# A change to a kernel

A Trainium2 kernel in raw Bass. Each change is traced through the code before it is run; then its result is given, and at the end why.

## The inputs

From the reference program:

~~~python
kernel_name = 'mk_adaln_d1_jaxref_r8_ba6dca'
_drawn_inputs = setup_inputs
def setup_inputs(seed: int=0):
    np.random.seed(seed)
    _w = jnp.asarray
    def _L0_attn_setup():
        import jax, jax.numpy as jnp
        import numpy as np
        DIM = 256
        HIDDEN = 256
        HEADS = 4
        HD = HIDDEN // HEADS
        EPS = 1e-06
        BATCH = 4
        SEQ = 256
        key = jax.random.key(seed)
        k0, k1, k2, k3 = jax.random.split(key, 4)
        s = 0.02
        x = jax.random.normal(k0, (BATCH, SEQ, DIM), dtype=jnp.float32)
        W_in = jax.random.normal(k1, (HIDDEN, DIM), dtype=jnp.float32) * s
        W_gate = jax.random.normal(k2, (4 * HIDDEN, HIDDEN), dtype=jnp.float32) * s
        b_gate = jnp.zeros((4 * HIDDEN,), dtype=jnp.float32)
        rms_w = jnp.ones((HD,), dtype=jnp.float32)
        W_out = jax.random.normal(k3, (DIM, HIDDEN), dtype=jnp.float32) * s
        return {'x': x, 'W_in': W_in, 'W_gate': W_gate, 'b_gate': b_gate, 'rms_w': rms_w, 'W_out': W_out}
    _L0_attn_in = _L0_attn_setup()
    def _L0_ffn_setup():
        import jax, jax.numpy as jnp
        import numpy as np
        H, I, E, TOP_K = (256, 176, 16, 6)
        IS = 352
        NORM_TOPK_PROB = False
        def _silu_and_mul(gate_up):
            d = gate_up.shape[-1] // 2
            g, u = (gate_up[..., :d], gate_up[..., d:])
            return jax.nn.silu(g) * u
        key = jax.random.key(seed)
        ks = jax.random.split(key, 6)
        s = 0.02
        return {'x': jax.random.normal(ks[0], (1, 256, H), jnp.float32), 'gate_w': jax.random.normal(ks[1], (E, H), jnp.float32) * s, 'w1': jax.random.normal(ks[2], (E, 2 * I, H), jnp.float32) * s, 'w2': jax.random.normal(ks[3], (E, H, I), jnp.float32) * s, 'shared_w1': jax.random.normal(ks[4], (2 * IS, H), jnp.float32) * s, 'shared_w2': jax.random.normal(ks[5], (H, IS), jnp.float32) * s}
    _L0_ffn_in = _L0_ffn_setup()
    _L0_c = _w((lambda *s: np.random.randn(*s).astype(np.float32) * 0.05)(4, 256))
    _L0_wmod = _w((lambda *s: np.random.randn(*s).astype(np.float32) * 0.05)(256, 6 * 256) * 256 ** (-0.5))
    _d = {'L0_attn_x': _L0_attn_in['x'], 'L0_attn_W_in': _L0_attn_in['W_in'], 'L0_attn_W_gate': _L0_attn_in['W_gate'], 'L0_attn_b_gate': _L0_attn_in['b_gate'], 'L0_attn_rms_w': _L0_attn_in['rms_w'], 'L0_attn_W_out': _L0_attn_in['W_out'], 'L0_ffn_gate_w': _L0_ffn_in['gate_w'], 'L0_ffn_w1': _L0_ffn_in['w1'], 'L0_ffn_w2': _L0_ffn_in['w2'], 'L0_ffn_shared_w1': _L0_ffn_in['shared_w1'], 'L0_ffn_shared_w2': _L0_ffn_in['shared_w2'], 'L0_c': _L0_c, 'L0_wmod': _L0_wmod}
    _x0 = _d['L0_attn_x']
    _d['L0_attn_x'] = jax.random.normal(jax.random.fold_in(jax.random.key(seed), 1), (4, 512, 256), dtype=_x0.dtype)
    del _x0
    return _d
def setup_inputs(seed=0):
    import zlib
    import numpy as np
    out = dict(_drawn_inputs(seed))
    spreads = {'L0_attn_b_gate': (0.0, 0.321), 'L0_attn_rms_w': (1.0, 0.6)}
    factors = {'L0_attn_W_in': 4.051,
     'L0_attn_W_gate': 3.961,
     'L0_ffn_gate_w': 8.0,
     'L0_ffn_w1': 8.0,
     'L0_ffn_w2': 8.0,
     'L0_ffn_shared_w1': 8.0,
     'L0_ffn_shared_w2': 8.0}
    for name, (base, spread) in spreads.items():
        noise = np.random.default_rng([zlib.crc32(name.encode()), seed]).standard_normal(out[name].shape)
        drawn = base * np.exp(spread * noise) if base else spread * noise
        out[name] = jnp.asarray(drawn.astype(out[name].dtype))
    for name, factor in factors.items():
        out[name] = (out[name] * factor).astype(out[name].dtype)
    return out
~~~

## The kernel

This version passes the check below. Parts that the changes do not touch are left out, as marked.

~~~python
from contextlib import ExitStack
import numpy as np
import concourse.bass as bass
from concourse import mybir
F32 = mybir.dt.float32
F32R = mybir.dt.float32r
I32 = mybir.dt.int32
ALU = mybir.AluOpType
ACT = mybir.ActivationFunctionType
AX = mybir.AxisListType
P = 128
BATCH, SEQ, DIM = 4, 512, 256
HEADS, HEAD_DIM = 4, 64
EXPERTS, EXPERT_HIDDEN, TOP_K = 16, 176, 6
SHARED_HIDDEN = 352
LN_EPS, RMS_EPS, GATE_FLOOR = 1e-5, 1e-6, 0.25
KT = DIM // P
TT = SEQ // P
GATE_C, GATE_I, GATE_F, GATE_O = range(4)
REFERENCE_GATES = (3, 0, 1, 2)
HEADS_PER_TILE = P // HEAD_DIM
SHARED_SLOTS = -(-SHARED_HIDDEN // P)
ROUTED_SLOTS = EXPERTS * EXPERT_HIDDEN // P
SLOTS = SHARED_SLOTS + ROUTED_SLOTS
UP_COLS = KT * 2 * P
SLOT_COLS = UP_COLS + DIM
SHIFT_A, SCALE_A, GAIN_A, SHIFT_B, SCALE_B, GAIN_B = range(6)
MODS = 6
MAX8 = 8
BIG_PROB = 2.0
RSQRT_SEED = float(0x5F3759DF)
DOWN_LAG = 2
ROUTING_RING = 4
DOWN_RING = 4
X_RING = 3
STAGING_SLOT = SLOTS - KT * (MODS + 4) * DIM // SLOT_COLS - 1
class Engine:
    def __init__(self, counts):
        self.steps, self.counts, self.waited = [], counts, {}
    def wait(self, *marks):
        for sem, value in marks:
            if self.waited.get(id(sem), 0) < value:
                self.waited[id(sem)] = value
                self.steps.append(lambda e, s=sem, v=value: e.wait_ge(s, v))
    def do(self, step, sem=None, by=1):
        if sem is None:
            self.steps.append(step)
            return None
        self.counts[id(sem)] = self.counts.get(id(sem), 0) + by
        self.steps.append(lambda e: step(e).then_inc(sem, by))
        return (sem, self.counts[id(sem)])
    def play(self, e):
        for step in self.steps:
            step(e)
def adaln_program(nc, x_in, w_in, w_gate_t, b_gate, rms_w, w_out_t, router_t, shared_w, routed_w,
                  cond_t, w_mod, out):
    ctx = ExitStack()
    with ctx:
        def sb(name, shape, dt=F32):
            return ctx.enter_context(nc.sbuf_tensor(name, shape, dt))
        def sem(name):
            return ctx.enter_context(nc.semaphore(name))
        routing_dram = nc.dram_tensor("routing_dram", [BATCH, EXPERTS, SEQ], F32, kind="Internal").ap()
# ... lines 64 to 77 left out
        mod = sb("mod", [P, MODS, KT, BATCH])
# ... lines 79 to 81 left out
        h_hi = [sb(f"h_hi{i}", [P, KT, SEQ], F32R) for i in range(2)]
        h_lo = [sb(f"h_lo{i}", [P, KT, SEQ], F32R) for i in range(2)]
# ... lines 84 to 88 left out
        h_full = gate_i
# ... lines 90 to 102 left out
        ln_in = sb("ln_in", [P, TT])
        ln_seed = sb("ln_seed", [P, TT], I32)
        ln_y = sb("ln_y", [P, TT], I32)
        ln_t = sb("ln_t", [P, TT])
        NORMS = KT * TT * HEADS_PER_TILE
        rms_in = sb("rms_in", [P, NORMS])
        rms_seed = sb("rms_seed", [P, NORMS], I32)
        rms_y = sb("rms_y", [P, NORMS], I32)
        rms_t = sb("rms_t", [P, NORMS])
# ... lines 112 to 116 left out
        PADDED = EXPERTS + MAX8 - TOP_K
# ... lines 118 to 130 left out
        def bank(name):
            return ctx.enter_context(nc.psum_tensor(name, [P, SEQ], F32))
        pre = [bank(f"pre{i}") for i in range(2)]
# ... lines 134 to 137 left out
        sp, pe, act, dve, pool = (Engine(counts) for _ in range(5))
# ... lines 139 to 141 left out
        W_PARTS = [(0, 1), (1, 3), (3, 7), (7, 12), (12, STAGING_SLOT), (STAGING_SLOT, SLOTS)]
# ... lines 143 to 146 left out
        s_const, s_setup_act, s_setup_dve, s_setup_pe = (sem(n) for n in (
            "s_const", "s_setup_act", "s_setup_dve", "s_setup_pe"))
        s_prep_pe, s_prep_act, s_prep_dve, s_prep_pool = (sem(n) for n in (
            "s_prep_pe", "s_prep_act", "s_prep_dve", "s_prep_pool"))
# ... lines 151 to 153 left out
        s_tanh, s_silu, s_routed, s_act, s_act_hi, s_act_lo = (sem(n) for n in (
            "s_tanh", "s_silu", "s_routed", "s_act", "s_act_hi", "s_act_lo"))
        def split_products(dst, pairs, sem_=None):
            last, n = None, 0
            for (a_hi, a_lo), (b_hi, b_lo) in pairs:
                for a, b in ((a_hi, b_hi), (a_hi, b_lo), (a_lo, b_hi)):
                    n += 1
                    first, end = n == 1, n == 3 * len(pairs)
                    last = pe.do(lambda e, a=a, b=b, f=first, l=end: e.matmul(dst, a, b, start=f, stop=l),
                                 sem_ if end else None)
            return last
        def load(queue, dst, src, sem_):
            return queue.do(lambda e: e.dma_start(dst, src), sem_, 16)
        x_in_rows = x_in.rearrange("b (t p) d -> b p t d", p=P)
# ... lines 168 to 170 left out
        FIRST_MODS = (SCALE_A + 1) * DIM
# ... lines 172 to 182 left out
        def load_slots(i):
            a, b = W_PARTS[i]
            src = shared_w[:, a:b, :] if b <= SHARED_SLOTS else routed_w[:, a - SHARED_SLOTS:b - SHARED_SLOTS, :]
            mark = load(sp, w_slots[:, a:b, :], src, s_w[i])
            for s in range(a, b):
                w_loaded[s] = mark
        for i in range(2):
            load_slots(i)
        x_loaded[1] = load(sp, x_rows[1][:, :, :], x_in_rows[1], s_x[1])
        for i in range(2, len(W_PARTS) - 1):
            load_slots(i)
        x_loaded[2] = load(sp, x_rows[2][:, :, :], x_in_rows[2], s_x[2])
        pool.do(lambda e: e.memset(ident[:, :], 0.0), s_const)
        pool.do(lambda e: e.memset(head_mean[:, :], 0.0), s_const)
        zeroed = pool.do(lambda e: e.memset(probs[:, :, EXPERTS:PADDED], BIG_PROB), s_const)
        pool.wait(zeroed)
        consts_in = pool.do(lambda e: e.affine_select(out=ident[:, :], in_=ident[:, :], compare_op=ALU.not_equal, fill=1.0,
                                          base=0, pattern=[[-1, P]], channel_multiplier=1), s_const)
        for h in range(HEADS_PER_TILE):
            pool.wait(consts_in)
            consts_in = pool.do(lambda e, h=h: e.memset(
                head_mean[h * HEAD_DIM:(h + 1) * HEAD_DIM, h:h + 1], 1.0 / HEAD_DIM), s_const)
        pool.wait(consts_in)
        act.wait(cond_in)
        m = act.do(lambda e: e.activation(cond_tanh[:, :, :], cond[:, :, :], ACT.Tanh, scale=0.5), s_setup_act)
        dve.wait(m)
        silu2 = dve.do(lambda e: e.scalar_tensor_tensor(
            out=cond_silu[:, :, :], in0=cond_tanh[:, :, :], scalar=1.0, in1=cond[:, :, :],
            op0=ALU.add, op1=ALU.mult), s_setup_dve)
        pe.wait(silu2, consts_in)
        mod_ps = sum_ps[0][:, 0:MODS * KT * BATCH]
        def modulation(first, last):
            for n in range(first * KT, last * KT):
                for k in range(KT):
                    m = pe.do(lambda e, n=n, k=k: e.matmul(
                        mod_ps[:, n * BATCH:(n + 1) * BATCH], w_mod_raw[:, k, n * P:(n + 1) * P],
                        cond_silu[:, k, :], start=k == 0, stop=k == KT - 1), s_setup_pe)
            dve.wait(m)
            m = dve.do(lambda e: e.tensor_scalar(
                mod[:, first:last], mod_ps[:, first * KT * BATCH:last * KT * BATCH].rearrange(
                    "p (m k b) -> p m k b", m=last - first, k=KT), 0.5, None, ALU.mult), s_setup_dve)
            dve.wait(m)
            return m
        def one_plus(i):
            m = dve.do(lambda e: e.tensor_scalar(mod[:, i], mod[:, i], 1.0, None, ALU.add), s_setup_dve)
            dve.wait(m)
            return m
        def floored_gain(i):
            m = dve.do(lambda e: e.tensor_scalar(gain_sign[:, :, :], mod[:, i], 0.0, 2.0, ALU.is_ge, ALU.mult),
                       s_setup_dve)
            dve.wait(m)
            m = dve.do(lambda e: e.tensor_scalar(gain_sign[:, :, :], gain_sign[:, :, :], -1.0, None, ALU.add),
                       s_setup_dve)
            dve.wait(m)
            m = dve.do(lambda e: e.tensor_tensor(gain_abs[:, :, :], mod[:, i], gain_sign[:, :, :], ALU.mult),
                       s_setup_dve)
            dve.wait(m)
            m = dve.do(lambda e: e.tensor_scalar(gain_abs[:, :, :], gain_abs[:, :, :], GATE_FLOOR, 0.5,
                                                 ALU.max, ALU.mult), s_setup_dve)
            dve.wait(m)
            m = dve.do(lambda e: e.tensor_tensor(mod[:, i], gain_abs[:, :, :], gain_sign[:, :, :], ALU.mult),
                       s_setup_dve)
            dve.wait(m)
            return m
        pe.wait(first_mods_in)
        modulation(SHIFT_A, SCALE_A + 1)
        first_mods_ready = one_plus(SCALE_A)
        dve.wait(small_in)
        bias_ready = dve.do(lambda e: e.tensor_scalar(half_bias[:, :], gate_bias[:, :], 0.5, None, ALU.mult),
                            s_setup_dve)
        w_gates_ready = {}
        combined_ps = [gate_ps[0], gate_ps[1], up_ps[0], up_ps[1]]
        def combine_weights():
            pe.wait(w_in_in, w_gate_in)
            for n, (half, k) in enumerate((half, k) for half in range(2) for k in range(KT)):
                cols = slice(half * SEQ, (half + 1) * SEQ)
                for kk in range(KT):
                    m = pe.do(lambda e, n=n, k=k, kk=kk, cols=cols: e.matmul(
                        combined_ps[n][:, :], w_in_raw[:, kk, k * P:(k + 1) * P], w_gate_raw[:, kk, cols],
                        start=kk == 0, stop=kk == KT - 1), s_setup_pe)
                act.wait(m)
                hi = act.do(lambda e, n=n, k=k, cols=cols: e.copy(w_gates_hi[:, k, cols], combined_ps[n][:, :]),
                            s_setup_act)
                dve.wait(hi)
                w_gates_ready[half] = dve.do(lambda e, n=n, k=k, cols=cols: e.tensor_tensor(
                    w_gates_lo[:, k, cols], combined_ps[n][:, :], w_gates_hi[:, k, cols].bitcast(F32),
                    ALU.subtract), s_setup_dve)
        def other_setup():
            pe.wait(other_mods_in)
            modulation(GAIN_A, MODS)
            m = one_plus(SCALE_B)
            for i in (GAIN_A, GAIN_B):
                m = floored_gain(i)
            sp.wait(m)
            load_slots(len(W_PARTS) - 1)
            return m
        act.wait(w_out_in)
        hi = act.do(lambda e: e.copy(w_out_hi[:, :, :], w_out_raw), s_setup_act)
        pool.wait(hi)
        w_out_ready = pool.do(lambda e: e.tensor_tensor(
            w_out_lo[:, :, :], w_out_raw, w_out_hi[:, :, :].bitcast(F32), ALU.subtract), s_const)
        pre_free = [[], []]
        def rsqrt(value, seed, y, tmp, sem_):
            yf = y.bitcast(F32)
            m = dve.do(lambda e: e.tensor_scalar(seed, value.bitcast(I32), 1, None, ALU.logical_shift_right), sem_)
            dve.wait(m)
            m = dve.do(lambda e: e.tensor_scalar(y, seed, -1.0, RSQRT_SEED, ALU.mult, ALU.add), sem_)
            for _ in range(3):
                dve.wait(m)
                m = dve.do(lambda e: e.tensor_tensor(tmp, value, yf, ALU.mult), sem_)
                dve.wait(m)
                m = dve.do(lambda e: e.scalar_tensor_tensor(out=tmp, in0=tmp, scalar=-0.5, in1=yf,
                                                            op0=ALU.mult, op1=ALU.mult), sem_)
                dve.wait(m)
                m = dve.do(lambda e: e.scalar_tensor_tensor(out=yf, in0=tmp, scalar=1.5, in1=yf,
                                                            op0=ALU.add, op1=ALU.mult), sem_)
            dve.wait(m)
            return m
        def norm_rows(rows, ready):
            dve.wait(*ready)
            for t in range(TT):
                m = dve.do(lambda e, t=t: e.bn_stats(stats[:, t, :], rows[:, t, :]), s_prep_dve)
            dve.wait(m)
            for t in range(TT):
                m = dve.do(lambda e, t=t: e.bn_aggr(mean_var[:, t, :], stats[:, t, :]), s_prep_dve)
            yield
            dve.wait(m)
            m = dve.do(lambda e: e.tensor_scalar(ln_in[:, :], mean_var[:, :, 1], LN_EPS, None, ALU.add), s_prep_dve)
            dve.wait(m)
            rsqrt(ln_in[:, :], ln_seed[:, :], ln_y[:, :], ln_t[:, :], s_prep_dve)
            inv = ln_y[:, :].bitcast(F32)
            for t in range(TT):
                m = dve.do(lambda e, t=t: e.tensor_scalar(
                    normed[:, t, :], rows[:, t, :], mean_var[:, t, 0:1], inv[:, t:t + 1],
                    ALU.subtract, ALU.mult), s_prep_dve)
            yield
            return m
        def split_rows(hi, lo, full, ready, hi_free):
            act.wait(ready, *hi_free)
            his = [act.do(lambda e, k=k: e.copy(hi[:, k, :], full[:, k, :]), s_prep_act) for k in range(KT)]
            los = []
            for k, (queue, sem_) in enumerate(((dve, s_prep_dve), (pool, s_prep_pool))):
                queue.wait(his[k])
                los.append(queue.do(lambda e, k=k: e.tensor_tensor(
                    lo[:, k, :], full[:, k, :], hi[:, k, :].bitcast(F32), ALU.subtract), sem_))
            return los
        def turn_and_modulate(b, normed_ready, mods_ready, scale, shift, h, h_free):
            pe.wait(normed_ready, consts_in)
            for k in range(KT):
                pe.wait(*pre_free[k])
                for t in range(TT):
                    m = pe.do(lambda e, k=k, t=t: e.transpose(
                        pre[k][:, t * P:(t + 1) * P], normed[:, t, k * P:(k + 1) * P], ident[:, :]),
                        s_prep_pe if t == TT - 1 else None)
                dve.wait(m, mods_ready)
                full = dve.do(lambda e, k=k: e.tensor_scalar(
                    h_full[:, k, :], pre[k][:, :], mod[:, scale, k, b:b + 1], mod[:, shift, k, b:b + 1],
                    ALU.mult, ALU.add), s_prep_dve)
                pre_free[k] = [full]
            yield
            los = split_rows(h_hi[h], h_lo[h], h_full, full, h_free)
            yield
            return full, los
        block_up_done = {}
        finished = {}
        prepared = {}
        h_ready = {}
        routing_ready = {}
        def prepare(b):
            rows, h = x_rows[b % X_RING], b % 2
            h_free = [block_up_done[b - 2]] if b >= 2 else []
            m = yield from norm_rows(rows, [x_loaded[b]])
            if b == 0:
                combine_weights()
            full, los = yield from turn_and_modulate(b, m, first_mods_ready, SCALE_A, SHIFT_A, h, h_free)
            def gate(p, which, k, dst, func, scale, bias):
                n = which * KT + k
                cols = slice(n * P, (n + 1) * P)
                pe.wait(w_gates_ready[which // 2], *pre_free[p])
                mm = split_products(pre[p][:, :], [
                    ((w_gates_hi[:, kk, cols], w_gates_lo[:, kk, cols]),
                     (h_hi[h][:, kk, :], h_lo[h][:, kk, :])) for kk in range(KT)], s_prep_pe)
                act.wait(mm, bias_ready)
                done = act.do(lambda e: e.activation(dst[:, k, :], pre[p][:, :], func, bias=bias[:, n:n + 1],
                                                     scale=scale), s_prep_act)
                pre_free[p] = [done]
                return mm, done
            def input_gates(k):
                _, c = gate(0, GATE_C, k, gate_c, ACT.Tanh, 1.0, gate_bias)
                _, i = gate(1, GATE_I, k, gate_i, ACT.Exp, 1.0, gate_bias)
                return c, i
            def other_gates(k):
                _, f = gate(0, GATE_F, k, gate_f, ACT.Tanh, 0.5, half_bias)
                mm, o = gate(1, GATE_O, k, gate_o, ACT.Tanh, 0.5, half_bias)
                return mm, f, o
            def gated_input(k, c, i):
                pool.wait(c, i)
                return pool.do(lambda e: e.tensor_tensor(gate_i[:, k, :], gate_i[:, k, :], gate_c[:, k, :],
                                                         ALU.mult), s_prep_pool)
            def recurrence(k, f, gated_in):
                dve.wait(f)
                m = dve.do(lambda e: e.tensor_scalar(gate_f[:, k, :], gate_f[:, k, :], 0.5, 0.5,
                                                     ALU.mult, ALU.add), s_prep_dve)
                dve.wait(m, gated_in)
                m = dve.do(lambda e: e.tensor_tensor_scan(
                    cell[:, k, :], gate_f[:, k, :], gate_i[:, k, :], 0.0, ALU.mult, ALU.add), s_prep_dve)
                act.wait(m)
                return act.do(lambda e: e.activation(square[:, k, :], cell[:, k, :], ACT.Square), s_prep_act)
            def mean_squares(k, squared):
                pe.wait(squared)
                if k == 0:
                    pe.wait(*pre_free[0])
                for t in range(TT):
                    at = (k * TT + t) * HEADS_PER_TILE
                    m = pe.do(lambda e, t=t, at=at: e.matmul(
                        pre[0][:, at:at + HEADS_PER_TILE], square[:, k, t * P:(t + 1) * P], head_mean[:, :],
                        start=True, stop=True), s_prep_pe)
                return m
            pe.wait(*los)
            c0, i0 = input_gates(0)
            yield
            gated0 = gated_input(0, c0, i0)
            _, f0, o0 = other_gates(0)
            yield
            squared0 = recurrence(0, f0, gated0)
            c1, i1 = input_gates(1)
            yield
            gated1 = gated_input(1, c1, i1)
            gates_done, f1, o1 = other_gates(1)
            yield
            mean_squares(0, squared0)
            squared1 = recurrence(1, f1, gated1)
            if b == 0:
                prepared["mods"] = other_setup()
            yield
            m = mean_squares(1, squared1)
            dve.wait(m)
            m = dve.do(lambda e: e.tensor_scalar(rms_in[:, :], pre[0][:, 0:NORMS], RMS_EPS, None, ALU.add), s_prep_dve)
            pre_free[0] = [m]
            yield
            dve.wait(m)
            rsqrt(rms_in[:, :], rms_seed[:, :], rms_y[:, :], rms_t[:, :], s_prep_dve)
            inv = rms_y[:, :].bitcast(F32).rearrange("p (n o) -> p n o", o=1)
            wide = inv_rms_wide.rearrange("p k t c -> p (k t c)").rearrange("p (n d) -> p n d", d=HEAD_DIM)
            spread = dve.do(lambda e: e.tensor_copy(wide, inv.broadcast_to([P, NORMS, HEAD_DIM])), s_prep_dve)
            yield
            pe.wait(spread)
            scaled = []
            for k in range(KT):
                pe.wait(*pre_free[k])
                for t in range(TT):
                    m = pe.do(lambda e, k=k, t=t: e.transpose(pre[k][:, t * P:(t + 1) * P],
                                                              inv_rms_wide[:, k, t, :], ident[:, :]), s_prep_pe)
                dve.wait(m)
                m = dve.do(lambda e, k=k: e.tensor_tensor(cell[:, k, :], cell[:, k, :], pre[k][:, :], ALU.mult),
                           s_prep_dve)
                pre_free[k] = [m]
                scaled.append(m)
            yield
            for k, o in enumerate((o0, o1)):
                act.wait(scaled[k])
                m = act.do(lambda e, k=k: e.activation(cell_tanh[:, k, :], cell[:, k, :], ACT.Tanh,
                                                       scale=rms_scale[:, 0:1]), s_prep_act)
                dve.wait(m, o)
                m = dve.do(lambda e, k=k: e.scalar_tensor_tensor(
                    out=cell_out[:, k, :], in0=gate_o[:, k, :], scalar=1.0, in1=cell_tanh[:, k, :],
                    op0=ALU.add, op1=ALU.mult), s_prep_dve)
            yield
            los = split_rows(cell_out_hi, cell_out_lo, cell_out, m, [])
            yield
            pe.wait(w_out_ready, *los)
            for k in range(KT):
                pe.wait(*pre_free[k])
                m = split_products(pre[k][:, :], [
                    ((w_out_hi[:, kk, k * P:(k + 1) * P], w_out_lo[:, kk, k * P:(k + 1) * P]),
                     (cell_out_hi[:, kk, :], cell_out_lo[:, kk, :])) for kk in range(KT)], s_prep_pe)
                act.wait(m, prepared["mods"])
                m = act.do(lambda e, k=k: e.activation(projected[:, k, :], pre[k][:, :], ACT.Copy,
                                                       scale=mod[:, GAIN_A, k, b:b + 1]), s_prep_act)
                pre_free[k] = [m]
            yield
            m = add_turned(rows, projected, m, s_prep_pe, s_prep_dve)
            yield
            m = yield from norm_rows(rows, [m])
            full, los = yield from turn_and_modulate(b, m, prepared["mods"], SCALE_B, SHIFT_B, h, [gates_done])
            h_ready[b] = los
            pe.wait(full, router_in, *pre_free[0])
            for t in range(TT):
                for k in range(KT):
                    m = pe.do(lambda e, t=t, k=k: e.matmul(
                        pre[0][:, t * EXPERTS:(t + 1) * EXPERTS], h_full[:, k, t * P:(t + 1) * P], router_w[:, k, :],
                        start=k == 0, stop=k == KT - 1), s_prep_pe)
            logits = pre[0][:, 0:TT * EXPERTS].rearrange("p (t x) -> p t x", x=EXPERTS)
            by_expert = lambda v: v.rearrange("p (t o) -> p t o", o=1).broadcast_to([P, TT, EXPERTS])
            dve.wait(m)
            m = dve.do(lambda e: e.tensor_reduce(neg_max[:, :], logits, AX.X, ALU.max, negate=True), s_prep_dve)
            dve.wait(m)
            m = dve.do(lambda e: e.tensor_tensor(shifted[:, :, :], logits, by_expert(neg_max[:, :]), ALU.add), s_prep_dve)
            pre_free[0] = [m]
            act.wait(m)
            m = act.do(lambda e: e.activation(exps[:, :, :], shifted[:, :, :], ACT.Exp), s_prep_act)
            yield
            dve.wait(m)
            m = dve.do(lambda e: e.tensor_reduce(exp_sum[:, :], exps[:, :, :], AX.X, ALU.add), s_prep_dve)
            dve.wait(m)
            m = dve.do(lambda e: e.reciprocal(exp_inv[:, :], exp_sum[:, :]), s_prep_dve)
            dve.wait(m)
            m = dve.do(lambda e: e.tensor_tensor(probs[:, :, 0:EXPERTS], exps[:, :, :], by_expert(exp_inv[:, :]),
                                                 ALU.mult), s_prep_dve)
            dve.wait(m, consts_in)
            for t in range(TT):
# ... lines 494 to 505 left out
            for t in range(TT):
                m = pe.do(lambda e, t=t: e.transpose(pre[1][0:EXPERTS, t * P:(t + 1) * P], routing[:, t, :],
                                                     ident[:, :]), s_prep_pe)
            dve.wait(m)
            if b >= 1:
                dve.wait(routing_ready[b - 1])
            m = dve.do(lambda e: e.tensor_copy(routing_t[:, :], pre[1][0:EXPERTS, :]), s_prep_dve)
            pre_free[1] = [m]
            sp.wait(m)
            routing_ready[b] = sp.do(lambda e: e.dma_start(routing_dram[b], routing_t[:, :]), s_routing_dram, 16)
        def add_turned(rows, source, ready, s_pe, s_dve):
            pe.wait(ready)
            for half in range(2):
                pe.wait(*pre_free[half])
                for t in range(TT // 2):
                    for k in range(KT):
                        m = pe.do(lambda e, half=half, t=t, k=k: e.transpose(
                            pre[half][:, t * DIM + k * P:t * DIM + (k + 1) * P],
                            source[:, k, (half * 2 + t) * P:(half * 2 + t + 1) * P], ident[:, :]), s_pe)
                dve.wait(m)
                part = rows[:, half * 2:half * 2 + 2, :].rearrange("p t d -> p (t d)")
                m = dve.do(lambda e, half=half, part=part: e.tensor_tensor(part, part, pre[half][:, :], ALU.add), s_dve)
                pre_free[half] = [m]
            return m
        def finish(b, summed):
            for k in range(KT):
                act.wait(summed, w_out_ready)
                m = act.do(lambda e, k=k: e.activation(mixed[:, k, :], sum_ps[k][:, :], ACT.Copy,
                                                       scale=mod[:, GAIN_B, k, b:b + 1]), s_fin_act)
            sums_read[b] = m
            yield
            m = add_turned(x_rows[b % X_RING], mixed, m, s_fin_pe, s_fin_dve)
            sp.wait(m)
            finished[b] = sp.do(lambda e: e.dma_start(out_rows[b], x_rows[b % X_RING][:, :, :]), s_store[b % X_RING], 16)
            if b + X_RING < BATCH:
                sp.wait(finished[b])
                x_loaded[b + X_RING] = load(sp, x_rows[b % X_RING][:, :, :], x_in_rows[b + X_RING], s_x[b % X_RING])
        sums_read = {}
        TOTAL = BATCH * SLOTS
        up_done, down_done, split_done, act_done, routed, silus, gated = {}, {}, {}, {}, {}, {}, {}
        row_loads = {}
        def split_slot(g):
            s = g % SLOTS
            up_raw, down_raw = w_slots[:, s, 0:UP_COLS], w_slots[:, s, UP_COLS:SLOT_COLS]
            act.wait(w_loaded[s])
            marks = []
            for queue, s_lo, dst_hi, dst_lo, raw, freed in (
                    (pool, s_up_lo, up_hi[g % 2], up_lo[g % 2], up_raw, up_done.get(g - 2)),
                    (dve, s_down_lo, down_hi[g % DOWN_RING], down_lo[g % DOWN_RING], down_raw,
                     down_done.get(g - DOWN_RING))):
                if freed:
                    act.wait(freed)
                hi = act.do(lambda e, d=dst_hi, r=raw: e.copy(d[:, :], r), s_split_hi)
                queue.wait(hi)
                marks.append(queue.do(lambda e, d=dst_lo, h=dst_hi, r=raw: e.tensor_tensor(
                    d[:, :], r, h[:, :].bitcast(F32), ALU.subtract), s_lo))
            split_done[g] = marks
        def load_rows(g):
            b, first = g // SLOTS, (g % SLOTS - SHARED_SLOTS) * P
            ring = routed_index(g) % ROUTING_RING
            sp.wait(routing_ready[b])
            before = [x for x in row_loads if row_loads[x][0] == ring]
            if before:
                sp.wait(routed[max(before)])
            at = 0
            while at < P:
                expert = (first + at) // EXPERT_HIDDEN
                to = min(P, (expert + 1) * EXPERT_HIDDEN - first)
                m = sp.do(lambda e, at=at, to=to, x=expert: e.dma_start(
                    routing_rows[ring][at:to, :], routing_dram[b, x:x + 1, :].broadcast_to([to - at, SEQ])),
                    s_rows[ring], 16)
                at = to
            row_loads[g] = (ring, m)
        def routed_index(g):
            return g // SLOTS * ROUTED_SLOTS + g % SLOTS - SHARED_SLOTS
        def is_shared(g):
            return g % SLOTS < SHARED_SLOTS
        def activate(g):
            buf, ring = hidden[g % 3], g % 2
            dve.wait(silus[g] if is_shared(g) else routed[g], up_done[g])
            m = dve.do(lambda e: e.tensor_tensor(buf[:, :], buf[:, :], up_ps[g % 2][:, :], ALU.mult), s_act)
            gated[g] = m
            act.wait(m)
            if g >= 2:
                act.wait(down_done[g - 2])
            hi = act.do(lambda e: e.copy(act_hi[ring][:, :], buf[:, :]), s_act_hi)
            dve.wait(hi)
            act_done[g] = dve.do(lambda e: e.tensor_tensor(
                act_lo[ring][:, :], buf[:, :], act_hi[ring][:, :].bitcast(F32), ALU.subtract), s_act_lo)
        def down(g):
            b, s = divmod(g, SLOTS)
            pe.wait(act_done[g], *split_done[g])
            if s == 0 and b >= 1:
                pe.wait(sums_read[b - 1])
            for k in range(KT):
                hi, lo = (w[g % DOWN_RING][:, k * P:(k + 1) * P] for w in (down_hi, down_lo))
                for n, (a, v) in enumerate(((hi, act_hi), (hi, act_lo), (lo, act_hi))):
                    m = pe.do(lambda e, k=k, a=a, v=v, n=n: e.matmul(
                        sum_ps[k][:, :], a, v[g % 2][:, :], start=s == 0 and n == 0,
                        stop=s == SLOTS - 1 and n == 2), s_down_mm if (k, n) == (KT - 1, 2) else None)
            down_done[g] = m
        def up(g):
            b = g // SLOTS
            pe.wait(*h_ready[b], *split_done[g])
            for name, ps, part, sem_ in (("gate", gate_ps, 0, s_gate_mm), ("up", up_ps, 1, s_up_mm)):
                if g >= 2:
                    pe.wait(gated[g - 2] if name == "up" else silus[g - 2])
                pairs = []
                for k in range(KT):
                    cols = slice((2 * k + part) * P, (2 * k + part + 1) * P)
                    pairs.append(((up_hi[g % 2][:, cols], up_lo[g % 2][:, cols]),
                                  (h_hi[b % 2][:, k, :], h_lo[b % 2][:, k, :])))
                m = split_products(ps[g % 2][:, :], pairs, sem_)
                if name == "gate":
                    gate_done = m
            up_done[g] = m
            if g % SLOTS == SLOTS - 1:
                block_up_done[b] = m
            return gate_done
        for _ in prepare(0):
            pass
        split_slot(0)
        preparing, finishing = iter(()), iter(())
        for g in range(TOTAL + DOWN_LAG):
            b, s = divmod(g, SLOTS)
            if g + 1 < TOTAL:
                split_slot(g + 1)
            if g < TOTAL:
                if s == 0 and b + 1 < BATCH:
                    preparing = prepare(b + 1)
                gate_done = up(g)
                if not is_shared(g):
                    load_rows(g)
                buf = hidden[g % 3]
                act.wait(gate_done)
                m = act.do(lambda e, g=g, buf=buf: e.activation(buf[:, :], gate_ps[g % 2][:, :], ACT.Tanh,
                                                                scale=0.5), s_tanh)
                dve.wait(m)
                silus[g] = dve.do(lambda e, g=g, buf=buf: e.scalar_tensor_tensor(
                    out=buf[:, :], in0=buf[:, :], scalar=1.0, in1=gate_ps[g % 2][:, :],
                    op0=ALU.add, op1=ALU.mult), s_silu)
                if not is_shared(g):
                    ring, rows_in = row_loads[g]
                    pool.wait(silus[g], rows_in)
                    routed[g] = pool.do(lambda e, buf=buf, ring=ring: e.tensor_tensor(
                        buf[:, :], buf[:, :], routing_rows[ring][:, :], ALU.mult), s_routed)
            if 0 <= g - 1 < TOTAL:
                activate(g - 1)
            if g >= DOWN_LAG:
                down(g - DOWN_LAG)
                if (g - DOWN_LAG) % SLOTS == SLOTS - 1:
                    finishing = finish((g - DOWN_LAG) // SLOTS, down_done[g - DOWN_LAG])
            next(finishing, None)
            next(preparing, None)
        for _ in finishing:
            pass
        for b in range(BATCH):
            sp.wait(finished[b])
        block = ctx.enter_context(nc.Block())
        block.sync(sp.play)
# ... lines 666 to 682 left out
def kernel(**inputs):
# ... lines 684 to 706 left out
    args = [nc.dram_tensor(n, v.shape, mybir.dt.from_np(v.dtype), kind="ExternalInput").ap()
            for n, v in arrays.items()]
    args.append(nc.dram_tensor("out", (BATCH, SEQ, DIM), F32, kind="ExternalOutput").ap())
# ... lines 710 to 712 left out
~~~

## The check

Each version is built for the chip and then run in the instruction-level simulator with its race detector on. The run must end, and the outputs must be finite and agree with the reference within bounds. A version can fail by a data race, a semaphore race, a deadlock, NaN or inf, wrong values, a read of memory that it has not written, or a refusal by the build. The simulator fills memory that was never written with NaN and refuses most reads of bytes that still belong to an earlier tile. The race detector takes semaphore waits and drains, with what follows from them, as order. Queue order serves between TensorE's matmuls and transposes, except in the row-tile case below; on another engine it does not order a compute instruction's write after an earlier compute instruction's read, whatever the distance. It also counts as data races, when nothing orders them, two engines on one PSUM bank and 32-partition quadrant, reads included; two matmuls from different row tiles of one tiling mode into one bank and quadrant; and two Pool instructions in which different Q7 cores both read or both write the same 16 partitions, the cores being counted from each operand's start partition. A wait on an engine's compute instruction covers its earlier compute instructions. Most reads of SBUF or PSUM bytes last written under another tensor's name are refused, padding included.

## Change 1, to the kernel above

~~~diff
--- before.py
+++ after.py
@@ -33,6 +33,7 @@
 ROUTING_RING = 4
 DOWN_RING = 4
 X_RING = 3
+PREPARE_AHEAD = 3
 STAGING_SLOT = SLOTS - KT * (MODS + 4) * DIM // SLOT_COLS - 1
 class Engine:
     def __init__(self, counts):
@@ -211,7 +212,9 @@
             op0=ALU.add, op1=ALU.mult), s_setup_dve)
         pe.wait(silu2, consts_in)
         mod_ps = sum_ps[0][:, 0:MODS * KT * BATCH]
+        mod_read = []
         def modulation(first, last):
+            pe.wait(*mod_read)
             for n in range(first * KT, last * KT):
                 for k in range(KT):
                     m = pe.do(lambda e, n=n, k=k: e.matmul(
@@ -221,6 +224,7 @@
             m = dve.do(lambda e: e.tensor_scalar(
                 mod[:, first:last], mod_ps[:, first * KT * BATCH:last * KT * BATCH].rearrange(
                     "p (m k b) -> p m k b", m=last - first, k=KT), 0.5, None, ALU.mult), s_setup_dve)
+            mod_read[:] = [m]
             dve.wait(m)
             return m
         def one_plus(i):
@@ -269,64 +273,68 @@
                     ALU.subtract), s_setup_dve)
         def other_setup():
             pe.wait(other_mods_in)
-            modulation(GAIN_A, MODS)
-            m = one_plus(SCALE_B)
-            for i in (GAIN_A, GAIN_B):
-                m = floored_gain(i)
-            sp.wait(m)
+            modulation(GAIN_A, GAIN_A + 1)
+            prepared[GAIN_A] = floored_gain(GAIN_A)
+            yield
+            modulation(SHIFT_B, SCALE_B + 1)
+            prepared[SCALE_B] = one_plus(SCALE_B)
+            yield
+            modulation(GAIN_B, MODS)
+            prepared[GAIN_B] = floored_gain(GAIN_B)
+            sp.wait(prepared[GAIN_B])
             load_slots(len(W_PARTS) - 1)
-            return m
+        prepared = {}
         act.wait(w_out_in)
         hi = act.do(lambda e: e.copy(w_out_hi[:, :, :], w_out_raw), s_setup_act)
         pool.wait(hi)
         w_out_ready = pool.do(lambda e: e.tensor_tensor(
             w_out_lo[:, :, :], w_out_raw, w_out_hi[:, :, :].bitcast(F32), ALU.subtract), s_const)
         pre_free = [[], []]
-        def rsqrt(value, seed, y, tmp, sem_):
+        def rsqrt(value, seed, y, tmp):
             yf = y.bitcast(F32)
-            m = dve.do(lambda e: e.tensor_scalar(seed, value.bitcast(I32), 1, None, ALU.logical_shift_right), sem_)
-            dve.wait(m)
-            m = dve.do(lambda e: e.tensor_scalar(y, seed, -1.0, RSQRT_SEED, ALU.mult, ALU.add), sem_)
+            m = dve.do(lambda e: e.tensor_scalar(seed, value.bitcast(I32), 1, None, ALU.logical_shift_right),
+                       s_prep_dve)
+            dve.wait(m)
+            m = dve.do(lambda e: e.tensor_scalar(y, seed, -1.0, RSQRT_SEED, ALU.mult, ALU.add), s_prep_dve)
             for _ in range(3):
-                dve.wait(m)
-                m = dve.do(lambda e: e.tensor_tensor(tmp, value, yf, ALU.mult), sem_)
-                dve.wait(m)
-                m = dve.do(lambda e: e.scalar_tensor_tensor(out=tmp, in0=tmp, scalar=-0.5, in1=yf,
-                                                            op0=ALU.mult, op1=ALU.mult), sem_)
-                dve.wait(m)
-                m = dve.do(lambda e: e.scalar_tensor_tensor(out=yf, in0=tmp, scalar=1.5, in1=yf,
-                                                            op0=ALU.add, op1=ALU.mult), sem_)
-            dve.wait(m)
+                for step in (lambda e: e.tensor_tensor(tmp, value, yf, ALU.mult),
+                             lambda e: e.tensor_tensor(tmp, tmp, yf, ALU.mult),
+                             lambda e: e.tensor_scalar(tmp, tmp, -0.5, 1.5, ALU.mult, ALU.add),
+                             lambda e: e.tensor_tensor(yf, yf, tmp, ALU.mult)):
+                    pool.wait(m)
+                    m = pool.do(step, s_prep_pool)
             return m
         def norm_rows(rows, ready):
             dve.wait(*ready)
             for t in range(TT):
                 m = dve.do(lambda e, t=t: e.bn_stats(stats[:, t, :], rows[:, t, :]), s_prep_dve)
             dve.wait(m)
+            yield
+            dve.wait(m)
             for t in range(TT):
                 m = dve.do(lambda e, t=t: e.bn_aggr(mean_var[:, t, :], stats[:, t, :]), s_prep_dve)
-            yield
             dve.wait(m)
             m = dve.do(lambda e: e.tensor_scalar(ln_in[:, :], mean_var[:, :, 1], LN_EPS, None, ALU.add), s_prep_dve)
             dve.wait(m)
-            rsqrt(ln_in[:, :], ln_seed[:, :], ln_y[:, :], ln_t[:, :], s_prep_dve)
+            m = rsqrt(ln_in[:, :], ln_seed[:, :], ln_y[:, :], ln_t[:, :])
+            yield
+            dve.wait(m)
             inv = ln_y[:, :].bitcast(F32)
             for t in range(TT):
                 m = dve.do(lambda e, t=t: e.tensor_scalar(
                     normed[:, t, :], rows[:, t, :], mean_var[:, t, 0:1], inv[:, t:t + 1],
                     ALU.subtract, ALU.mult), s_prep_dve)
-            yield
             return m
         def split_rows(hi, lo, full, ready, hi_free):
-            act.wait(ready, *hi_free)
-            his = [act.do(lambda e, k=k: e.copy(hi[:, k, :], full[:, k, :]), s_prep_act) for k in range(KT)]
+            dve.wait(ready, *hi_free)
+            his = [dve.do(lambda e, k=k: e.tensor_copy(hi[:, k, :], full[:, k, :]), s_prep_dve) for k in range(KT)]
             los = []
             for k, (queue, sem_) in enumerate(((dve, s_prep_dve), (pool, s_prep_pool))):
                 queue.wait(his[k])
                 los.append(queue.do(lambda e, k=k: e.tensor_tensor(
                     lo[:, k, :], full[:, k, :], hi[:, k, :].bitcast(F32), ALU.subtract), sem_))
             return los
-        def turn_and_modulate(b, normed_ready, mods_ready, scale, shift, h, h_free):
+        def turn_and_modulate(b, normed_ready, mods_ready, scale, shift, h, h_users):
             pe.wait(normed_ready, consts_in)
             for k in range(KT):
                 pe.wait(*pre_free[k])
@@ -334,27 +342,25 @@
                     m = pe.do(lambda e, k=k, t=t: e.transpose(
                         pre[k][:, t * P:(t + 1) * P], normed[:, t, k * P:(k + 1) * P], ident[:, :]),
                         s_prep_pe if t == TT - 1 else None)
-                dve.wait(m, mods_ready)
-                full = dve.do(lambda e, k=k: e.tensor_scalar(
-                    h_full[:, k, :], pre[k][:, :], mod[:, scale, k, b:b + 1], mod[:, shift, k, b:b + 1],
-                    ALU.mult, ALU.add), s_prep_dve)
+                act.wait(m, mods_ready)
+                full = act.do(lambda e, k=k: e.activation(
+                    h_full[:, k, :], pre[k][:, :], ACT.Identity, bias=mod[:, shift, k, b:b + 1],
+                    scale=mod[:, scale, k, b:b + 1]), s_prep_act)
                 pre_free[k] = [full]
             yield
-            los = split_rows(h_hi[h], h_lo[h], h_full, full, h_free)
-            yield
+            los = split_rows(h_hi[h], h_lo[h], h_full, full, h_users())
             return full, los
         block_up_done = {}
         finished = {}
-        prepared = {}
         h_ready = {}
         routing_ready = {}
         def prepare(b):
             rows, h = x_rows[b % X_RING], b % 2
-            h_free = [block_up_done[b - 2]] if b >= 2 else []
+            h_users = lambda: [block_up_done[b - 2]] if b >= 2 else []
             m = yield from norm_rows(rows, [x_loaded[b]])
             if b == 0:
                 combine_weights()
-            full, los = yield from turn_and_modulate(b, m, first_mods_ready, SCALE_A, SHIFT_A, h, h_free)
+            full, los = yield from turn_and_modulate(b, m, first_mods_ready, SCALE_A, SHIFT_A, h, h_users)
             def gate(p, which, k, dst, func, scale, bias):
                 n = which * KT + k
                 cols = slice(n * P, (n + 1) * P)
@@ -398,6 +404,7 @@
                         pre[0][:, at:at + HEADS_PER_TILE], square[:, k, t * P:(t + 1) * P], head_mean[:, :],
                         start=True, stop=True), s_prep_pe)
                 return m
+            yield
             pe.wait(*los)
             c0, i0 = input_gates(0)
             yield
@@ -413,15 +420,19 @@
             mean_squares(0, squared0)
             squared1 = recurrence(1, f1, gated1)
             if b == 0:
-                prepared["mods"] = other_setup()
+                other = other_setup()
+                next(other)
             yield
             m = mean_squares(1, squared1)
             dve.wait(m)
             m = dve.do(lambda e: e.tensor_scalar(rms_in[:, :], pre[0][:, 0:NORMS], RMS_EPS, None, ALU.add), s_prep_dve)
             pre_free[0] = [m]
-            yield
-            dve.wait(m)
-            rsqrt(rms_in[:, :], rms_seed[:, :], rms_y[:, :], rms_t[:, :], s_prep_dve)
+            if b == 0:
+                next(other)
+            dve.wait(m)
+            m = rsqrt(rms_in[:, :], rms_seed[:, :], rms_y[:, :], rms_t[:, :])
+            yield
+            dve.wait(m)
             inv = rms_y[:, :].bitcast(F32).rearrange("p (n o) -> p n o", o=1)
             wide = inv_rms_wide.rearrange("p k t c -> p (k t c)").rearrange("p (n d) -> p n d", d=HEAD_DIM)
             spread = dve.do(lambda e: e.tensor_copy(wide, inv.broadcast_to([P, NORMS, HEAD_DIM])), s_prep_dve)
@@ -438,6 +449,8 @@
                            s_prep_dve)
                 pre_free[k] = [m]
                 scaled.append(m)
+            if b == 0:
+                next(other, None)
             yield
             for k, o in enumerate((o0, o1)):
                 act.wait(scaled[k])
@@ -456,16 +469,16 @@
                 m = split_products(pre[k][:, :], [
                     ((w_out_hi[:, kk, k * P:(k + 1) * P], w_out_lo[:, kk, k * P:(k + 1) * P]),
                      (cell_out_hi[:, kk, :], cell_out_lo[:, kk, :])) for kk in range(KT)], s_prep_pe)
-                act.wait(m, prepared["mods"])
+                act.wait(m, prepared[GAIN_A])
                 m = act.do(lambda e, k=k: e.activation(projected[:, k, :], pre[k][:, :], ACT.Copy,
                                                        scale=mod[:, GAIN_A, k, b:b + 1]), s_prep_act)
                 pre_free[k] = [m]
             yield
             m = add_turned(rows, projected, m, s_prep_pe, s_prep_dve)
-            yield
             m = yield from norm_rows(rows, [m])
-            full, los = yield from turn_and_modulate(b, m, prepared["mods"], SCALE_B, SHIFT_B, h, [gates_done])
+            full, los = yield from turn_and_modulate(b, m, prepared[SCALE_B], SCALE_B, SHIFT_B, h, lambda: [gates_done])
             h_ready[b] = los
+            yield
             pe.wait(full, router_in, *pre_free[0])
             for t in range(TT):
                 for k in range(KT):
@@ -529,7 +542,7 @@
             return m
         def finish(b, summed):
             for k in range(KT):
-                act.wait(summed, w_out_ready)
+                act.wait(summed, w_out_ready, prepared[GAIN_B])
                 m = act.do(lambda e, k=k: e.activation(mixed[:, k, :], sum_ps[k][:, :], ACT.Copy,
                                                        scale=mod[:, GAIN_B, k, b:b + 1]), s_fin_act)
             sums_read[b] = m
@@ -622,8 +635,7 @@
             if g % SLOTS == SLOTS - 1:
                 block_up_done[b] = m
             return gate_done
-        for _ in prepare(0):
-            pass
+        print("stages", 1 + sum(1 for _ in prepare(0)))
         split_slot(0)
         preparing, finishing = iter(()), iter(())
         for g in range(TOTAL + DOWN_LAG):
@@ -631,8 +643,10 @@
             if g + 1 < TOTAL:
                 split_slot(g + 1)
             if g < TOTAL:
-                if s == 0 and b + 1 < BATCH:
-                    preparing = prepare(b + 1)
+                upcoming, start = divmod(g + PREPARE_AHEAD, SLOTS)
+                if (start == 0 or g == 0) and upcoming + 1 < BATCH:
+                    assert next(preparing, None) is None
+                    preparing = prepare(upcoming + 1)
                 gate_done = up(g)
                 if not is_shared(g):
                     load_rows(g)
~~~

### Trace

**Step 1, hunks in order.**
- `PREPARE_AHEAD = 3` is new.
- `modulation` gains `mod_read`, over bank `sum_ps[0]`.
- `other_setup` becomes a generator with two yields and three keys in `prepared`; `sp` waits on the GAIN_B mark before the last `load_slots`.
- `rsqrt`: two DVE steps stay, twelve steps go to Pool on `s_prep_pool`.
- `norm_rows`: the yields move.
- `split_rows`: the `hi` copies move from ACT to DVE.
- `turn_and_modulate`: `h_full` (alias of `gate_i`) is written by ACT from `pre[k]`; `h_users` is called late.
- `prepare`: yields move; three `next(other)` calls replace one call.
- `finish` waits on `prepared[GAIN_B]`.
- The main loop starts `prepare` three slots early, with an assert.

**Step 2, modulation.** With `start=k == 0` per four-column group, each group ends before the next opens, so cleared written-bits harm nothing. Can PE write `sum_ps[0]` while DVE reads it? The first call waits on an empty list; later calls meet `pe.wait(*mod_read)`, the mark of the tensor_scalar that read the bank. The ranges (2,3), (3,5), (5,6) cover GAIN_A, SHIFT_B with SCALE_B, and GAIN_B. The `m=last - first` values 1, 2, 1 fit the sliced widths 8, 16, 8. `down(0)` later writes the same bank; PE by then has waited on DVE's second `normed`, queued after the last modulation read.

**Step 3, other_setup.** The first `next` gives GAIN_A, the second SCALE_B, and `next(other, None)` runs to the end. All three occur before `act.wait(m, prepared[GAIN_A])`, before the second turn reads `prepared[SCALE_B]`, and before `finish`. `load_slots(5)` is recorded within `prepare(0)`, so `w_loaded[18..24]` exist before use. Its `sp` wait follows the last modulation matmuls through DVE, and PE issued `combine_weights` earlier. The staging of `w_out_raw` is not shown; its Pool reader precedes the Pool `los` on which PE waited, so it is covered in any case. The signs and floors write `gain_sign` and `gain_abs` with a DVE wait after each step.

**Step 4, rsqrt on Pool.** The operands are SBUF fp32, legal for Pool. The steps give v·y, v·y², 1.5−0.5·v·y², then y times that: the same Newton step. `m` before the loop is the DVE mark of `y`; each Pool step waits on the preceding one, so the in-place `tmp` is ordered. The lambdas are appended immediately through `do(step)`, whose argument binds each one. Every operand starts at partition 0, so each core keeps its own rows. Can DVE rewrite `ln_in` while Pool reads? Each caller does `dve.wait(m)` on the last Pool mark before going on. For the next DVE write of `ln_y`, after the `normed` steps read it, DVE has waited on `full`, ACT's mark behind PE's wait on `normed`. `rms_y` is read by `spread`, on which PE waits, and DVE later waits on PE.

**Step 5, split_rows.** The Trainium skill says DVE order alone does not protect a same-engine read-after-write, so each one needs a wait or an explicit drain. `dve.wait(ready, *hi_free)` precedes the copies; `queue.wait(his[k])` precedes each subtraction. PE waits on both `los`; the DVE one follows both copies, so `hi[1]` is covered. Who still reads the old `h_hi[h]`? In the first half it is `up` of block b−2, closed by `block_up_done[b - 2]`; in the second half the gate matmuls, closed by `gates_done`. Pool's old read of `hi[1]` precedes those PE users. `cell_out_hi` has an empty list, yet DVE has waited on later PE work through `add_turned`. The DVE output dtype is F32R, as the DVE-made `lo` already is; `lo` is computed from the actual `hi`, so the rounding is compensated.

**Step 6, h_full by ACT.** `out = func(scale*in+bias)` with two `[P,1]` operands is what the ScalarE page of the Trainium skill allows. The value is pre·scale+shift, unchanged. `act.wait(m, mods_ready)` covers PE and the modulations; `pre_free[k]` becomes the ACT mark.

Old readers of `h_full` are DVE, Pool (`lo[1]`) and PE. In the second half, ACT waited on both scans for `square`. In the first half of `prepare(2)`, the write is issued at g=24, but PE waits on `h_ready[1]` only in `up(25)`. Does anything else order Pool's `lo[1]` read from `prepare(1)`? Pool's new `rsqrt` is later on Pool; DVE waits on it, PE waits on `normed`, ACT waits on PE. That closes it. The router's PE read was waited for by DVE before `shifted`, and ACT waited on that for `exps`. `gate_i` is next overwritten by Exp behind `pe.wait(*los)`, so readers are done.

**Step 7, schedule by numbers.** SLOTS is 3+22=25, TOTAL 100. At g=0, `upcoming`=0 starts `prepare(1)`. At g=22, divmod(25,25)=(1,0) starts `prepare(2)`; at g=47, `prepare(3)`; at g=72, 3+1<4 is false.

Printed yields: two in norm, one in turn, then one before the gates, five through the second recurrence, one after the rms rsqrt, one after `spread`, one after scaling, one after `cell_out`, one after its split, one after projection, two norm, one turn, one after `h_ready`, one after `exps`: 20, so at least 21 stages. Calls at g=0..21 number 22, and even one hidden yield in lines 494 to 505 fits. `h_ready[1]` exists before `up(25)`, and `routing_ready[1]` before `load_rows(28)`.

**Step 8, late lookup.** `prepare(2)` calls fall at g=22, 23, 24, 25. Is `block_up_done[0]` present when `h_users()` runs? The turn yields in the third call, g=24; the lambda is evaluated at g=25, after `up(24)` stored the key. For `prepare(3)`, the fourth call is g=50 and key 1 was stored at g=49. `x_loaded[3]` is set at g=27, well before 47. Every wait names a mark already recorded, so the queues have no cycle.

**Step 9, overlap with finish.** `finish(0)` writes `mixed` at g=26 and turns it at g=27. `prepare(2)` is in calls 5 and 6 there: gates into `gate_c`, `gate_i`, `gate_f`, `gate_o`. Formerly these were calls 2 and 3. PSUM: each of these stages sets `pre_free` before it ends, and the long hold of `pre[0]` between `mean_squares(0)` and `rms_in` lies at g=30 to 31, away from `finish`. The storage of `mixed` is in left-out lines, so an alias with a gate buffer cannot be excluded or asserted from the printed code.

**Step 10, remaining places.** The removed yield after `add_turned` leaves `norm_rows(rows, [m])` with its wait. `bn_aggr` follows a repeated DVE wait. `gates_done` is the last gate matmul. `print` has no effect on the chip program.

**Step 11, forecast.** No printed line yields a fault. The riskiest new access is ACT's write to `h_full` at g=24 after Pool's earlier read; `dve.wait(m)` on the Pool `rsqrt` mark, passed on by PE and ACT, closes it. The early overwrite of `h_hi[0]` is closed by the late `block_up_done`. The remaining doubt is the unseen storage of `mixed`. A pass is expected.

Verdict before the run: it passes the check (chance of passing: 79 in 100).

### Result

The version passed the check.

## Why change 1 passed

A near version failed with a data race:

~~~text
PsumBankConflict: PSUM bank conflict (core 0): PE WRITE(sum_ps0) and the earlier DVE READ(sum_ps0) both use PSUM bank 6, partitions 0-31, and nothing orders them: the earlier instruction is DVE instruction #31 and engine PE is only synchronized with DVE instructions through #30.
Prior Instruction I-4279 : DVE TensorScalarPtr wait:S[s_setup_pe]>=20 out=[dt.float32@mod_set+16:[[48, 128], [1, 8]]] in=[dt.float32@sum_ps0_set+16:[[512, 128], [1, 8]], 0.5] op0=AluOpType.mult reverse0=False op1=AluOpType.bypass reverse1=False apply_transpose=False is_tensor_scalar_addr=False is_scalar_tensor_tensor=False is_tensor_tensor_scan=False negate_second_output=False  update:S[s_setup_dve]++1
[cut]
~~~

From that version to this one:

~~~diff
--- before.py
+++ after.py
@@ -213,5 +213,7 @@
         pe.wait(silu2, consts_in)
         mod_ps = sum_ps[0][:, 0:MODS * KT * BATCH]
+        mod_read = []
         def modulation(first, last):
+            pe.wait(*mod_read)
             for n in range(first * KT, last * KT):
                 for k in range(KT):
@@ -223,4 +225,5 @@
                 mod[:, first:last], mod_ps[:, first * KT * BATCH:last * KT * BATCH].rearrange(
                     "p (m k b) -> p m k b", m=last - first, k=KT), 0.5, None, ALU.mult), s_setup_dve)
+            mod_read[:] = [m]
             dve.wait(m)
             return m
@@ -402,4 +405,5 @@
                         start=True, stop=True), s_prep_pe)
                 return m
+            yield
             pe.wait(*los)
             c0, i0 = input_gates(0)
~~~

The change most easily breaks where `other_setup` now calls `modulation` three times on one bank, `sum_ps[0]`. PE fills it, DVE's tensor_scalar copies it to `mod`, and the next call's matmuls write the same bank. The line that keeps this right is `pe.wait(*mod_read)`, fed by `mod_read[:] = [m]`.

The near version lacks both. Its message names the pair: DVE reads 8 columns at `sum_ps0_set+16` after `s_setup_pe` reaches 20. That is 8 first matmuls, 8 in `combine_weights` and 4 for GAIN_A, so it is the GAIN_A read. The PE write is likely the first SHIFT_B matmul, issued by the second `next(other)`. PE knew DVE only through #30, and the read is #31. Between the two calls PE waits only on `squared1`, whose DVE scan precedes that read.

The columns differ, but the message's rule counts bank and partitions, and the PSUM page says the same of the chip.

The passing kernel had one `modulation(GAIN_A, MODS)` there. Its distance from the first modulation was covered by `pe.wait(normed_ready, consts_in)`, on a DVE mark later than the first read.

The trace in hindsight. The forecast was right. Step 2 decided it: it asked whether PE can write `sum_ps[0]` while DVE reads, and closed that with `pe.wait(*mod_read)`, exactly what the near version lacks. Recounted: widths 8, 16, 8; 20 printed yields against 22 calls; the fourth calls at g=25 and g=50 follow the keys stored at g=24 and g=49. Step 9 left the storage of `mixed` open, on left-out lines; the pass settles it for the check, as it does the possible hidden yield of step 7. Step 3 also met left-out staging of `w_out_raw`, but argued from a printed Pool reader.

To carry over. When one PSUM fill-and-read is split into several on the same bank, check that PE waits on the previous engine read before each new fill, even where the columns are disjoint.
